# Conditional residual kernel: split-precision bias product, finer final-tile drain, reordered first loads and a restructured TensorE product loop

A Trainium2 kernel in raw Bass, reviewed for correctness before it was run.

## The reference

~~~python
import numpy as np
import jax
import jax.numpy as jnp
def _softmax(x, axis=-1):
    return jax.nn.softmax(x, axis=axis)
def _gelu(x):
    return jax.nn.gelu(x, approximate=True)
def _silu(x):
    return jax.nn.silu(x)
def _sigmoid(x):
    return jax.nn.sigmoid(x)
def _layernorm(x, axis=-1, eps=1e-05):
    m = jnp.mean(x, axis=axis, keepdims=True)
    v = jnp.var(x, axis=axis, keepdims=True)
    return (x - m) / jnp.sqrt(v + eps)
def _scatter_add(tgt, idx, src, axis=0):
    return tgt.at[idx].add(src)
def _segment_sum(src, seg, n):
    return jax.ops.segment_sum(src, seg, n)
kernel_name = 'mk_cond_resid_d1_seqx_r2_babfcd'
def setup_inputs(seed: int=0):
    np.random.seed(seed)
    _w = jnp.asarray
    def _rec_inputs():
        import jax
        import jax.numpy as jnp
        _rk = jax.random.key(seed)
        x = 4.136e-05 + 0.9999 * jax.random.normal(jax.random.fold_in(_rk, 1), (128, 128, 512), jnp.float32)
        _lenS = 128 - jax.random.randint(jax.random.fold_in(_rk, 7), (128,), 0, max(1, 128 // 4) + 1, jnp.int32)
        _lenS2 = 128 - jax.random.randint(jax.random.fold_in(_rk, 8), (128,), 0, max(1, 128 // 4) + 1, jnp.int32)
        cond_1024 = -0.00499425 + 1.0058 * jax.random.normal(jax.random.fold_in(_rk, 11), (128, 512), jnp.float32)
        return (x, cond_1024)
    x, cond_1024 = _rec_inputs()
    def _L0_cond_setup():
        import jax, jax.numpy as jnp
        import numpy as np
        B, N, D, C = (32, 128, 512, 512)
        key = jax.random.key(seed)
        k1, k2, k3, k4 = jax.random.split(key, 4)
        scale = 1.0 / np.sqrt(D)
        return {'encoded_utterance': jax.random.normal(k1, (B, D), dtype=jnp.float32), 'element_embeddings': jax.random.normal(k2, (B, N, D), dtype=jnp.float32), 'weight_matrix': jax.random.normal(k3, (2 * D, C), dtype=jnp.float32) * scale, 'W_proj': jax.random.normal(k4, (D, D), dtype=jnp.float32) * scale, 'b_proj': jnp.zeros((D,), dtype=jnp.float32)}
    _L0_cond_all = _L0_cond_setup()
    _L0_cond_in = {k: v for k, v in _L0_cond_all.items() if k in ('weight_matrix', 'W_proj', 'b_proj')}
    del _L0_cond_all
    return {'x': x, 'cond_1024': cond_1024, 'L0_cond_weight_matrix': _L0_cond_in['weight_matrix'], 'L0_cond_W_proj': _L0_cond_in['W_proj'], 'L0_cond_b_proj': _L0_cond_in['b_proj']}
def reference(x, cond_1024, L0_cond_weight_matrix, L0_cond_W_proj, L0_cond_b_proj):
    import jax
    import jax.numpy as jnp
    def _L0_cond_ref(encoded_utterance, element_embeddings, weight_matrix, W_proj, b_proj):
        import jax, jax.numpy as jnp
        import numpy as np
        B, N, D, C = (32, 128, 512, 512)
        u = jax.nn.gelu(encoded_utterance @ W_proj + b_proj, approximate=False)
        W_u, W_e = (weight_matrix[:D], weight_matrix[D:])
        logits = (u @ W_u)[:, None, :] + jnp.einsum('bnd,dc->bnc', element_embeddings, W_e)
        return logits
    x = x + _L0_cond_ref(cond_1024, x, L0_cond_weight_matrix, L0_cond_W_proj, L0_cond_b_proj)
    return x
_drawn_inputs = setup_inputs
def setup_inputs(seed=0):
    import zlib
    import numpy as np
    out = dict(_drawn_inputs(seed))
    spreads = {'L0_cond_b_proj': (0.0, 0.1)}
    factors = {}
    for name, (base, spread) in spreads.items():
        noise = np.random.default_rng([zlib.crc32(name.encode()), seed]).standard_normal(out[name].shape)
        drawn = base * np.exp(spread * noise) if base else spread * noise
        out[name] = jnp.asarray(drawn.astype(out[name].dtype))
    for name, factor in factors.items():
        out[name] = (out[name] * factor).astype(out[name].dtype)
    return out
~~~

## The kernel before

This version passed the check below.

~~~python
from contextlib import ExitStack
import concourse.bass as bass
from concourse import mybir
F32 = mybir.dt.float32
F32R = mybir.dt.float32r
BF16 = mybir.dt.bfloat16
ALU = mybir.AluOpType
ACT = mybir.ActivationFunctionType
P = 128
Q = 32
NQ = P // Q
TILES_PER_CHUNK = 2
CHUNKS_PER_GROUP = 4
N_RAW = 2
N_SPLIT = 4
N_BANKS = 4
N_STORE = 4
LEAD = 4
DIRECT = 2
WARM_UP = (5, 0, 1)
def build_cond_residual(nc, x, cond, weight_matrix, w_proj, b_proj, out):
    B, N, D = x.shape
    C = weight_matrix.shape[1]
    assert B == P and D == C == 4 * P
    NJ = D // P
    NM = B // Q
    T = TILES_PER_CHUNK
    G = CHUNKS_PER_GROUP * T
    TILE = NM * P
    CHUNKS = N // T
    PER_TURN = N_RAW * CHUNKS_PER_GROUP
    TURNS = CHUNKS // PER_TURN
    assert T == 2 and PER_TURN % N_SPLIT == 0 and PER_TURN == 2 * N_STORE and N_BANKS == N_SPLIT
    assert DIRECT == 2 and N_BANKS >= DIRECT + 2
    w_u_dram = weight_matrix[0:D, :].rearrange("(p j) c -> p j c", j=NJ)
    w_e_dram = weight_matrix[D:2 * D, :].rearrange("(p j) c -> p j c", j=NJ)
    w_proj_dram = w_proj.rearrange("(p j) c -> p j c", j=NJ)
    b_proj_dram = b_proj.rearrange("(p j) -> p j", j=NJ)
    x_dram = x.rearrange("(i m) n (q w) -> q i m n w", m=NM, q=NQ)
    with ExitStack() as ctx:
        def sb(name, shape, dt=F32):
            return ctx.enter_context(nc.sbuf_tensor(name, shape, dt))
        def sem(name):
            return ctx.enter_context(nc.semaphore(name))
        x_raw = [sb(f"x_raw{s}", [P, G * TILE]) for s in range(N_RAW)]
        x_t = [sb(f"x_t{s}", [P, T, NJ, B]) for s in range(N_SPLIT)]
        x_hi = [sb(f"x_hi{s}", [P, T, NJ, B], F32R) for s in range(N_SPLIT)]
        x_lo = [sb(f"x_lo{s}", [P, T, NJ, B], F32R) for s in range(N_SPLIT)]
        y = [sb(f"y{s}", [P, 2 * T, C]) for s in range(N_STORE)]
        w_e = sb("w_e", [P, NJ, C])
        w_hi = sb("w_hi", [P, NJ, C], F32R)
        w_lo = sb("w_lo", [P, NJ, C], F32R)
        w_proj_sb = sb("w_proj_sb", [P, NJ, C])
        w_u = sb("w_u", [P, NJ, C])
        b_proj_sb = sb("b_proj_sb", [P, NJ])
        cond_sb = sb("cond_sb", [B, D])
        cond_t = sb("cond_t", [P, NJ, B])
        u_t = sb("u_t", [P, NJ, B])
        bias = sb("bias", [P, C])
        ident = sb("ident", [P, P])
        zeros = sb("zeros", [P, C], BF16)
        scratch = sb("scratch", [P, 1])
        banks = [ctx.enter_context(nc.psum_tensor(f"banks{s}", [P, T, C], F32)) for s in range(N_BANKS)]
        direct_psum = [banks[DIRECT][:, t, :].rearrange("p (j b) -> p j b", j=NJ) for t in range(T)]
        cond_psum = banks[N_BANKS - 1][:, 1, :].rearrange("p (j b) -> p j b", j=NJ)
        h_psum = banks[N_BANKS - 1][:, 0, :].rearrange("p (e b) -> p e b", e=NJ)
        bias_psum = banks[N_BANKS - 1][:, 1, :]
        cond_loaded = sem("cond_loaded")
        w_proj_loaded = sem("w_proj_loaded")
        b_proj_loaded = sem("b_proj_loaded")
        w_e_loaded = [sem(f"w_e_loaded{j}") for j in range(NJ)]
        w_u_loaded = sem("w_u_loaded")
        direct_loaded = [sem(f"direct_loaded{n}") for n in range(3)]
        first_blocks_loaded = [sem(f"first_blocks_loaded{n}") for n in range(2)]
        x_loaded = [sem(f"x_loaded{s}") for s in range(N_RAW)]
        zeros_ready = sem("zeros_ready")
        scratch_written = sem("scratch_written")
        ident_zeroed = sem("ident_zeroed")
        ident_ready = sem("ident_ready")
        cond_flipped = sem("cond_flipped")
        cond_ready = sem("cond_ready")
        h_ready = sem("h_ready")
        u_ready = sem("u_ready")
        bias_summed = sem("bias_summed")
        bias_ready = sem("bias_ready")
        w_diag_ready = sem("w_diag_ready")
        w_hi_ready = [sem(f"w_hi_ready{j}") for j in range(NJ)]
        w_lo_ready = [sem(f"w_lo_ready{j}") for j in range(NJ)]
        direct_flipped = sem("direct_flipped")
        direct_hi_ready = sem("direct_hi_ready")
        direct_lo_ready = sem("direct_lo_ready")
        turned = sem("turned")
        hi_ready = sem("hi_ready")
        lo_ready = sem("lo_ready")
        multiplied = sem("multiplied")
        last_multiplied = sem("last_multiplied")
        evacuated = sem("evacuated")
        last_evacuated = sem("last_evacuated")
        stored = [sem(f"stored{s}") for s in range(N_STORE)]
        last_stored = sem("last_stored")
        block = ctx.enter_context(nc.Block())
        LOADS = NQ * 16
        def raw_block(slot, tile, count):
            return x_raw[slot][:, tile * TILE:(tile + count) * TILE].rearrange(
                "p (m n w) -> p m n w", m=NM, n=count)
        direct = x_raw[0][:, 0:DIRECT * T * TILE].rearrange("p (n d) -> p n d", n=DIRECT * T)
        @block.sync
        def _(sp):
            def load_x(slot, n, tile, count, loaded):
                for q in range(NQ):
                    sp.dma_start(raw_block(slot, tile, count)[Q * q:Q * (q + 1)],
                                 x_dram[q, :, :, bass.ds(n, count), :]).then_inc(loaded, 16)
            def store(slot, n):
                sp.dma_start(out[:, bass.ds(n, 2 * T), :], y[slot][:, :, :]).then_inc(stored[slot], 16)
            def load_direct(n, tile, count):
                sp.dma_start(direct[:, tile:tile + count, :], x[:, tile:tile + count, :]).then_inc(direct_loaded[n], 16)
            def load_w_e(j):
                sp.dma_start(w_e[:, j, :], w_e_dram[:, j, :]).then_inc(w_e_loaded[j], 16)
            load_direct(0, 0, 1)
            load_direct(1, 1, 1)
            for j in range(NJ):
                load_w_e(j)
            load_direct(2, T, T)
            sp.dma_start(cond_sb[:, :], cond).then_inc(cond_loaded, 16)
            sp.dma_start(w_proj_sb[:, :, :], w_proj_dram).then_inc(w_proj_loaded, 16)
            sp.dma_start(b_proj_sb[:, :], b_proj_dram).then_inc(b_proj_loaded, 16)
            load_x(0, DIRECT * T, DIRECT * T, T, first_blocks_loaded[0])
            sp.dma_start(w_u[:, :, :], w_u_dram).then_inc(w_u_loaded, 16)
            load_x(0, (DIRECT + 1) * T, (DIRECT + 1) * T, T, first_blocks_loaded[1])
            load_x(1, G, 0, G, x_loaded[1])
            def turn(it, first, last):
                for s in range(N_RAW):
                    chunk = it * PER_TURN + s * CHUNKS_PER_GROUP
                    if not last:
                        sp.wait_ge(turned, chunk + CHUNKS_PER_GROUP - DIRECT)
                        if first and s == 0:
                            sp.wait_ge(direct_flipped, DIRECT * T)
                        load_x(s, (chunk + PER_TURN) * T, 0, G, x_loaded[s])
                    if not (first and s == 0):
                        sp.wait_ge(evacuated, chunk)
                        store((2 * s - 1) % N_STORE, (chunk - 2) * T)
                    sp.wait_ge(evacuated, chunk + 2)
                    store(2 * s, chunk * T)
            turn(0, True, False)
            with sp.Fori(1, TURNS - 1) as it:
                turn(it, False, False)
            turn(TURNS - 1, False, True)
            sp.wait_ge(evacuated, CHUNKS - 1)
            sp.dma_start(out[:, N - 2 * T:N - T, :], y[N_STORE - 1][:, 0:T, :]).then_inc(last_stored, 16)
            for t in range(T):
                sp.wait_ge(last_evacuated, t + 1)
                sp.dma_start(out[:, N - T + t, :], y[N_STORE - 1][:, T + t, :]).then_inc(last_stored, 16)
            for s in range(N_STORE - 1):
                sp.wait_ge(stored[s], 16 * TURNS)
            sp.wait_ge(stored[N_STORE - 1], 16 * (TURNS - 1))
            sp.wait_ge(last_stored, 16 * (T + 1))
        @block.gpsimd
        def _(pool):
            pool.memset(ident[:, :], 0.0).then_inc(ident_zeroed, 1)
            pool.wait_ge(ident_zeroed, 1)
            pool.affine_select(out=ident[:, :], in_=ident[:, :], compare_op=ALU.not_equal, fill=1.0,
                               base=0, pattern=[[-1, P]], channel_multiplier=1).then_inc(ident_ready, 1)
            pool.wait_ge(ident_ready, 1)
            for j in range(NJ):
                pool.wait_ge(w_e_loaded[j], 16)
                diag = w_e[:, j, :].rearrange("p (a r) -> p a r", r=NJ)[:, :, j]
                pool.tensor_tensor(diag, diag, ident[:, :], ALU.add).then_inc(w_diag_ready, 1)
            def lo(chunk, s, first):
                pool.wait_ge(hi_ready, chunk + 1 - DIRECT)
                if not first:
                    pool.wait_ge(multiplied, chunk - N_SPLIT + 1)
                pool.tensor_tensor(x_lo[s][:, :, :, :], x_t[s][:, :, :, :], x_hi[s][:, :, :, :].bitcast(F32),
                                   ALU.subtract).then_inc(lo_ready, 1)
            for c in range(DIRECT, N_SPLIT):
                lo(c, c, True)
            with pool.Fori(1, CHUNKS // N_SPLIT) as it:
                for s in range(N_SPLIT):
                    lo(it * N_SPLIT + s, s, False)
        @block.scalar
        def _(act):
            def direct_hi(n):
                act.wait_ge(direct_flipped, n + 1)
                act.copy(x_hi[n // T][:, n % T, :, :], direct_psum[n % T]).then_inc(direct_hi_ready, 1)
            act.wait_ge(zeros_ready, 1)
            act.copy(scratch[:, :], zeros[:, 0:1]).then_inc(scratch_written, 1)
            for n in range(T):
                direct_hi(n)
            for j in range(1, NJ):
                act.wait_ge(w_diag_ready, j + 1)
                act.copy(w_hi[:, j, :], w_e[:, j, :]).then_inc(w_hi_ready[j], 1)
            for n in range(T, DIRECT * T):
                direct_hi(n)
            def hi(chunk, s, first):
                act.wait_ge(turned, chunk + 1 - DIRECT)
                if not first:
                    act.wait_ge(multiplied, chunk - N_SPLIT + 1)
                act.copy(x_hi[s][:, :, :, :], x_t[s][:, :, :, :]).then_inc(hi_ready, 1)
            hi(2, 2, True)
            act.wait_ge(h_ready, 1)
            act.wait_ge(b_proj_loaded, 16)
            for e in range(NJ):
                last = act.activation(u_t[:, e, :], h_psum[:, e, :], ACT.Gelu, bias=b_proj_sb[:, e:e + 1])
            last.then_inc(u_ready, 1)
            for c in range(3, N_SPLIT):
                hi(c, c, True)
            with act.Fori(1, CHUNKS // N_SPLIT) as it:
                for s in range(N_SPLIT):
                    hi(it * N_SPLIT + s, s, False)
        @block.vector
        def _(dve):
            def transpose(out_, in_):
                return dve.transpose(out_.rearrange("p j (i m) -> p m j i", m=NM),
                                     in_.rearrange("p m (k j) -> p m j k", k=Q))
            def transpose_chunk(chunk, c, raw, first):
                if not first:
                    dve.wait_ge(lo_ready, chunk - N_SPLIT + 1 - DIRECT)
                for t in range(T):
                    last = transpose(x_t[c % N_SPLIT][:, t, :, :], raw[:, :, t, :])
                last.then_inc(turned, 1)
            def evacuate(it, c, first):
                dve.wait_ge(multiplied, it * PER_TURN + c + 1)
                if c % 2 == 0 and not first:
                    dve.wait_ge(stored[c // 2], 16 * it)
                dve.tensor_tensor(y[c // 2][:, c % 2 * T:(c % 2 + 1) * T, :], banks[c % N_BANKS][:, :, :],
                                  bias[:, :].unsqueeze(1).to_broadcast([P, T, C]), ALU.add).then_inc(evacuated, 1)
            dve.memset(zeros[:, :], 0.0).then_inc(zeros_ready, 1)
            def direct_lo(n):
                dve.wait_ge(direct_hi_ready, n + 1)
                dve.tensor_tensor(x_lo[n // T][:, n % T, :, :], direct_psum[n % T],
                                  x_hi[n // T][:, n % T, :, :].bitcast(F32), ALU.subtract).then_inc(direct_lo_ready, 1)
            dve.wait_ge(w_diag_ready, 1)
            dve.tensor_copy(w_hi[:, 0, :], w_e[:, 0, :]).then_inc(w_hi_ready[0], 1)
            for n in range(T):
                direct_lo(n)
            for j in range(NJ):
                dve.wait_ge(w_hi_ready[j], 1)
                dve.tensor_tensor(w_lo[:, j, :], w_e[:, j, :], w_hi[:, j, :].bitcast(F32),
                                  ALU.subtract).then_inc(w_lo_ready[j], 1)
            for n in range(T, DIRECT * T):
                direct_lo(n)
            dve.wait_ge(cond_flipped, 1)
            dve.tensor_copy(cond_t[:, :, :], cond_psum).then_inc(cond_ready, 1)
            for c in range(DIRECT, LEAD + 1):
                if c < N_SPLIT:
                    dve.wait_ge(first_blocks_loaded[c - DIRECT], LOADS)
                    transpose_chunk(c, c, raw_block(0, c * T, T), True)
                else:
                    dve.wait_ge(x_loaded[1], LOADS)
                    transpose_chunk(c, c, raw_block(1, 0, G)[:, :, 0:T, :], True)
            dve.wait_ge(bias_summed, 1)
            dve.tensor_copy(bias[:, :], bias_psum).then_inc(bias_ready, 1)
            dve.wait_ge(bias_ready, 1)
            def turn(it, first, last):
                for c in range(PER_TURN):
                    ahead = c + LEAD
                    if not (last and ahead >= PER_TURN) and not (first and ahead <= LEAD):
                        group, at = divmod(ahead % PER_TURN, CHUNKS_PER_GROUP)
                        if at == 0:
                            dve.wait_ge(x_loaded[group], (it + 1) * LOADS)
                        raw = raw_block(group, 0, G)[:, :, at * T:(at + 1) * T, :]
                        transpose_chunk(it * PER_TURN + ahead, ahead % PER_TURN, raw, first and ahead < N_SPLIT + DIRECT)
                    if not (last and c == PER_TURN - 1):
                        evacuate(it, c, first)
            turn(0, True, False)
            with dve.Fori(1, TURNS - 1) as it:
                turn(it, False, False)
            turn(TURNS - 1, False, True)
            for t in range(T):
                dve.wait_ge(last_multiplied, t + 1)
                dve.tensor_tensor(y[N_STORE - 1][:, T + t, :], banks[N_BANKS - 1][:, t, :], bias[:, :],
                                  ALU.add).then_inc(last_evacuated, 1)
        @block.tensor
        def _(pe):
            def warm_up(n):
                for _ in range(n):
                    pe.matmul(banks[N_BANKS - 1][:, 0, :], zeros[:, 0:P], zeros[:, :], start=True, stop=True)
            def flip(psum, rows, done):
                for j in range(NJ):
                    last = pe.transpose(psum[:, j, :], rows.rearrange("b (p j) -> b j p", j=NJ)[:, j, :], ident[:, :])
                last.then_inc(done, 1)
            pe.wait_ge(zeros_ready, 1)
            pe.wait_ge(ident_ready, 1)
            for t in range(T):
                warm_up(WARM_UP[t])
                pe.wait_ge(direct_loaded[t], 16)
                flip(direct_psum[t], direct[:, t, :], direct_flipped)
            def product(bank, a, b, j, first=False, last=False):
                return pe.matmul(bank, a[:, j, :], b[:, j, :], start=first, stop=last)
            warm_up(WARM_UP[T])
            for j in range(NJ + 1):
                if j < NJ:
                    pe.wait_ge(w_hi_ready[j], 1)
                    for t in range(T):
                        if j == 0:
                            pe.wait_ge(direct_hi_ready, t + 1)
                        product(banks[0][:, t, :], x_hi[0][:, t], w_hi, j, first=(j == 0))
                    for t in range(T):
                        if j == 0:
                            pe.wait_ge(direct_lo_ready, t + 1)
                        product(banks[0][:, t, :], x_lo[0][:, t], w_hi, j)
                if j > 0:
                    pe.wait_ge(w_lo_ready[j - 1], 1)
                    for t in range(T):
                        last = product(banks[0][:, t, :], x_hi[0][:, t], w_lo, j - 1, last=(j == NJ))
                if j == NJ - 2:
                    pe.wait_ge(direct_loaded[2], 16)
                    for t in range(T):
                        flip(direct_psum[t], direct[:, T + t, :], direct_flipped)
            last.then_inc(multiplied, 1)
            pe.wait_ge(cond_loaded, 16)
            flip(cond_psum, cond_sb[:, :], cond_flipped)
            def products(chunk, s, first, by_tile=False):
                if isinstance(chunk, int) and chunk < DIRECT:
                    pe.wait_ge(direct_lo_ready, DIRECT * T)
                else:
                    pe.wait_ge(lo_ready, chunk + 1 - DIRECT)
                if not first:
                    pe.wait_ge(evacuated, chunk - N_BANKS + 1)
                for t in range(T):
                    if first and s == N_BANKS - 1 and t == 1:
                        pe.wait_ge(bias_ready, 1)
                    for j in range(NJ):
                        product(banks[s][:, t, :], x_hi[s][:, t], w_hi, j, first=(j == 0))
                        product(banks[s][:, t, :], x_hi[s][:, t], w_lo, j)
                        last = product(banks[s][:, t, :], x_lo[s][:, t], w_hi, j, last=(j == NJ - 1))
                    if by_tile:
                        last.then_inc(last_multiplied, 1)
                if not by_tile:
                    last.then_inc(multiplied, 1)
            products(1, 1, True)
            pe.wait_ge(cond_ready, 1)
            pe.wait_ge(w_proj_loaded, 16)
            w_proj_cols = w_proj_sb[:, :, :].rearrange("p j (d e) -> p j e d", e=NJ)
            for e in range(NJ):
                for j in range(NJ):
                    last = pe.matmul(h_psum[:, e, :], w_proj_cols[:, j, e, :], cond_t[:, j, :],
                                     start=(j == 0), stop=(j == NJ - 1))
            last.then_inc(h_ready, 1)
            products(2, 2, True)
            pe.wait_ge(u_ready, 1)
            pe.wait_ge(w_u_loaded, 16)
            for e in range(NJ):
                last = pe.matmul(bias_psum, u_t[:, e, :], w_u[:, e, :], start=(e == 0), stop=(e == NJ - 1))
            last.then_inc(bias_summed, 1)
            products(3, 3, True)
            with pe.Fori(1, CHUNKS // N_SPLIT - 1) as it:
                for s in range(N_SPLIT):
                    products(it * N_SPLIT + s, s, False)
            for c in range(CHUNKS - N_SPLIT, CHUNKS):
                products(c, c % N_SPLIT, False, by_tile=(c == CHUNKS - 1))
_INS = ["x", "cond_1024", "L0_cond_weight_matrix", "L0_cond_W_proj", "L0_cond_b_proj"]
def kernel(**inputs):
    import numpy as np
    import concourse.bacc as bacc
    from concourse.bass_utils import run_bass_kernel_spmd
    nc = bacc.Bacc("TRN2", target_bir_lowering=False, num_devices=1)
    arrays, args = {}, []
    for name in _INS:
        a = np.ascontiguousarray(inputs[name])
        arrays[f"in_{name}"] = a
        args.append(nc.dram_tensor(f"in_{name}", a.shape, mybir.dt.from_np(a.dtype), kind="ExternalInput").ap())
    out = nc.dram_tensor("out", inputs["x"].shape, F32, kind="ExternalOutput").ap()
    build_cond_residual(nc, *args, out)
    result = run_bass_kernel_spmd(nc, [arrays], core_ids=[0])
    return result.results[0]["out"]
~~~

## The change

The change shortens the head and tail of the kernel. The bias product `u @ W_u` moves from plain fp32 matmuls to the three-pass float32r hi/lo scheme already used for the main product, with ScalarE making the hi parts and VectorE the lo parts. The first `w_e` slice is loaded ahead of the direct tiles, and the warm-up matmuls are redistributed. At the end, the last tile is multiplied, evacuated and stored as two column halves listed in `PIECES`, so that the first half drains while the second is still being computed.

~~~diff
--- before.py
+++ after.py
@@ -16,9 +16,9 @@
 N_BANKS = 4
 N_STORE = 4
 LEAD = 4
 DIRECT = 2
-WARM_UP = (5, 0, 1)
+WARM_UP = (6, 0, 0)
 def build_cond_residual(nc, x, cond, weight_matrix, w_proj, b_proj, out):
     B, N, D = x.shape
     C = weight_matrix.shape[1]
     assert B == P and D == C == 4 * P
@@ -30,8 +30,9 @@
     CHUNKS = N // T
     PER_TURN = N_RAW * CHUNKS_PER_GROUP
     TURNS = CHUNKS // PER_TURN
     assert T == 2 and PER_TURN % N_SPLIT == 0 and PER_TURN == 2 * N_STORE and N_BANKS == N_SPLIT
+    PIECES = [(t, slice(0, C)) for t in range(T - 1)] + [(T - 1, slice(0, C // 2)), (T - 1, slice(C // 2, C))]
     assert DIRECT == 2 and N_BANKS >= DIRECT + 2
     w_u_dram = weight_matrix[0:D, :].rearrange("(p j) c -> p j c", j=NJ)
     w_e_dram = weight_matrix[D:2 * D, :].rearrange("(p j) c -> p j c", j=NJ)
     w_proj_dram = w_proj.rearrange("(p j) c -> p j c", j=NJ)
@@ -54,9 +55,13 @@
         w_u = sb("w_u", [P, NJ, C])
         b_proj_sb = sb("b_proj_sb", [P, NJ])
         cond_sb = sb("cond_sb", [B, D])
         cond_t = sb("cond_t", [P, NJ, B])
+        w_u_hi = sb("w_u_hi", [P, NJ, C], F32R)
+        w_u_lo = sb("w_u_lo", [P, NJ, C], F32R)
         u_t = sb("u_t", [P, NJ, B])
+        u_hi = sb("u_hi", [P, NJ, B], F32R)
+        u_lo = sb("u_lo", [P, NJ, B], F32R)
         bias = sb("bias", [P, C])
         ident = sb("ident", [P, P])
         zeros = sb("zeros", [P, C], BF16)
         scratch = sb("scratch", [P, 1])
@@ -80,8 +85,12 @@
         cond_flipped = sem("cond_flipped")
         cond_ready = sem("cond_ready")
         h_ready = sem("h_ready")
         u_ready = sem("u_ready")
+        u_hi_ready = sem("u_hi_ready")
+        u_lo_ready = sem("u_lo_ready")
+        w_u_hi_ready = sem("w_u_hi_ready")
+        w_u_lo_ready = sem("w_u_lo_ready")
         bias_summed = sem("bias_summed")
         bias_ready = sem("bias_ready")
         w_diag_ready = sem("w_diag_ready")
         w_hi_ready = [sem(f"w_hi_ready{j}") for j in range(NJ)]
@@ -115,11 +124,12 @@
             def load_direct(n, tile, count):
                 sp.dma_start(direct[:, tile:tile + count, :], x[:, tile:tile + count, :]).then_inc(direct_loaded[n], 16)
             def load_w_e(j):
                 sp.dma_start(w_e[:, j, :], w_e_dram[:, j, :]).then_inc(w_e_loaded[j], 16)
+            load_w_e(0)
             load_direct(0, 0, 1)
             load_direct(1, 1, 1)
-            for j in range(NJ):
+            for j in range(1, NJ):
                 load_w_e(j)
             load_direct(2, T, T)
             sp.dma_start(cond_sb[:, :], cond).then_inc(cond_loaded, 16)
             sp.dma_start(w_proj_sb[:, :, :], w_proj_dram).then_inc(w_proj_loaded, 16)
@@ -146,15 +156,15 @@
                 turn(it, False, False)
             turn(TURNS - 1, False, True)
             sp.wait_ge(evacuated, CHUNKS - 1)
             sp.dma_start(out[:, N - 2 * T:N - T, :], y[N_STORE - 1][:, 0:T, :]).then_inc(last_stored, 16)
-            for t in range(T):
-                sp.wait_ge(last_evacuated, t + 1)
-                sp.dma_start(out[:, N - T + t, :], y[N_STORE - 1][:, T + t, :]).then_inc(last_stored, 16)
+            for n, (t, cols) in enumerate(PIECES):
+                sp.wait_ge(last_evacuated, n + 1)
+                sp.dma_start(out[:, N - T + t, cols], y[N_STORE - 1][:, T + t, cols]).then_inc(last_stored, 16)
             for s in range(N_STORE - 1):
                 sp.wait_ge(stored[s], 16 * TURNS)
             sp.wait_ge(stored[N_STORE - 1], 16 * (TURNS - 1))
-            sp.wait_ge(last_stored, 16 * (T + 1))
+            sp.wait_ge(last_stored, 16 * (1 + len(PIECES)))
         @block.gpsimd
         def _(pool):
             pool.memset(ident[:, :], 0.0).then_inc(ident_zeroed, 1)
             pool.wait_ge(ident_zeroed, 1)
@@ -195,13 +205,17 @@
                 if not first:
                     act.wait_ge(multiplied, chunk - N_SPLIT + 1)
                 act.copy(x_hi[s][:, :, :, :], x_t[s][:, :, :, :]).then_inc(hi_ready, 1)
             hi(2, 2, True)
+            act.wait_ge(w_u_loaded, 16)
+            act.copy(w_u_hi[:, :, :], w_u[:, :, :]).then_inc(w_u_hi_ready, 1)
             act.wait_ge(h_ready, 1)
             act.wait_ge(b_proj_loaded, 16)
             for e in range(NJ):
                 last = act.activation(u_t[:, e, :], h_psum[:, e, :], ACT.Gelu, bias=b_proj_sb[:, e:e + 1])
             last.then_inc(u_ready, 1)
+            act.wait_ge(u_ready, 1)
+            act.copy(u_hi[:, :, :], u_t[:, :, :]).then_inc(u_hi_ready, 1)
             for c in range(3, N_SPLIT):
                 hi(c, c, True)
             with act.Fori(1, CHUNKS // N_SPLIT) as it:
                 for s in range(N_SPLIT):
@@ -244,10 +258,16 @@
                 if c < N_SPLIT:
                     dve.wait_ge(first_blocks_loaded[c - DIRECT], LOADS)
                     transpose_chunk(c, c, raw_block(0, c * T, T), True)
                 else:
+                    dve.wait_ge(w_u_hi_ready, 1)
+                    dve.tensor_tensor(w_u_lo[:, :, :], w_u[:, :, :], w_u_hi[:, :, :].bitcast(F32),
+                                      ALU.subtract).then_inc(w_u_lo_ready, 1)
                     dve.wait_ge(x_loaded[1], LOADS)
                     transpose_chunk(c, c, raw_block(1, 0, G)[:, :, 0:T, :], True)
+            dve.wait_ge(u_hi_ready, 1)
+            dve.tensor_tensor(u_lo[:, :, :], u_t[:, :, :], u_hi[:, :, :].bitcast(F32),
+                              ALU.subtract).then_inc(u_lo_ready, 1)
             dve.wait_ge(bias_summed, 1)
             dve.tensor_copy(bias[:, :], bias_psum).then_inc(bias_ready, 1)
             dve.wait_ge(bias_ready, 1)
             def turn(it, first, last):
@@ -264,11 +284,11 @@
             turn(0, True, False)
             with dve.Fori(1, TURNS - 1) as it:
                 turn(it, False, False)
             turn(TURNS - 1, False, True)
-            for t in range(T):
-                dve.wait_ge(last_multiplied, t + 1)
-                dve.tensor_tensor(y[N_STORE - 1][:, T + t, :], banks[N_BANKS - 1][:, t, :], bias[:, :],
+            for n, (t, cols) in enumerate(PIECES):
+                dve.wait_ge(last_multiplied, n + 1)
+                dve.tensor_tensor(y[N_STORE - 1][:, T + t, cols], banks[N_BANKS - 1][:, t, cols], bias[:, cols],
                                   ALU.add).then_inc(last_evacuated, 1)
         @block.tensor
         def _(pe):
             def warm_up(n):
@@ -308,47 +328,58 @@
                         flip(direct_psum[t], direct[:, T + t, :], direct_flipped)
             last.then_inc(multiplied, 1)
             pe.wait_ge(cond_loaded, 16)
             flip(cond_psum, cond_sb[:, :], cond_flipped)
-            def products(chunk, s, first, by_tile=False):
-                if isinstance(chunk, int) and chunk < DIRECT:
-                    pe.wait_ge(direct_lo_ready, DIRECT * T)
-                else:
-                    pe.wait_ge(lo_ready, chunk + 1 - DIRECT)
-                if not first:
-                    pe.wait_ge(evacuated, chunk - N_BANKS + 1)
+            def three_passes(bank, a_hi, a_lo, b_hi, b_lo, cols=slice(0, C)):
+                for j in range(NJ):
+                    pe.matmul(bank, a_hi[:, j, :], b_hi[:, j, cols], start=(j == 0), stop=False)
+                    pe.matmul(bank, a_hi[:, j, :], b_lo[:, j, cols], start=False, stop=False)
+                    last = pe.matmul(bank, a_lo[:, j, :], b_hi[:, j, cols], start=False, stop=(j == NJ - 1))
+                return last
+            def products(s):
                 for t in range(T):
-                    if first and s == N_BANKS - 1 and t == 1:
-                        pe.wait_ge(bias_ready, 1)
-                    for j in range(NJ):
-                        product(banks[s][:, t, :], x_hi[s][:, t], w_hi, j, first=(j == 0))
-                        product(banks[s][:, t, :], x_hi[s][:, t], w_lo, j)
-                        last = product(banks[s][:, t, :], x_lo[s][:, t], w_hi, j, last=(j == NJ - 1))
-                    if by_tile:
-                        last.then_inc(last_multiplied, 1)
-                if not by_tile:
-                    last.then_inc(multiplied, 1)
-            products(1, 1, True)
+                    yield three_passes(banks[s][:, t, :], x_hi[s][:, t], x_lo[s][:, t], w_hi, w_lo)
+            pe.wait_ge(direct_lo_ready, DIRECT * T)
+            *_, last = products(1)
+            last.then_inc(multiplied, 1)
             pe.wait_ge(cond_ready, 1)
             pe.wait_ge(w_proj_loaded, 16)
             w_proj_cols = w_proj_sb[:, :, :].rearrange("p j (d e) -> p j e d", e=NJ)
             for e in range(NJ):
                 for j in range(NJ):
                     last = pe.matmul(h_psum[:, e, :], w_proj_cols[:, j, e, :], cond_t[:, j, :],
                                      start=(j == 0), stop=(j == NJ - 1))
             last.then_inc(h_ready, 1)
-            products(2, 2, True)
-            pe.wait_ge(u_ready, 1)
-            pe.wait_ge(w_u_loaded, 16)
-            for e in range(NJ):
-                last = pe.matmul(bias_psum, u_t[:, e, :], w_u[:, e, :], start=(e == 0), stop=(e == NJ - 1))
-            last.then_inc(bias_summed, 1)
-            products(3, 3, True)
+            pe.wait_ge(lo_ready, 1)
+            *_, last = products(2)
+            last.then_inc(multiplied, 1)
+            pe.wait_ge(w_u_hi_ready, 1)
+            pe.wait_ge(w_u_lo_ready, 1)
+            pe.wait_ge(u_hi_ready, 1)
+            pe.wait_ge(u_lo_ready, 1)
+            three_passes(bias_psum, u_hi, u_lo, w_u_hi, w_u_lo).then_inc(bias_summed, 1)
+            pe.wait_ge(lo_ready, 2)
+            for t, last in enumerate(products(3)):
+                if t == 0:
+                    pe.wait_ge(bias_ready, 1)
+            last.then_inc(multiplied, 1)
             with pe.Fori(1, CHUNKS // N_SPLIT - 1) as it:
                 for s in range(N_SPLIT):
-                    products(it * N_SPLIT + s, s, False)
-            for c in range(CHUNKS - N_SPLIT, CHUNKS):
-                products(c, c % N_SPLIT, False, by_tile=(c == CHUNKS - 1))
+                    pe.wait_ge(lo_ready, it * N_SPLIT + s + 1 - DIRECT)
+                    pe.wait_ge(evacuated, it * N_SPLIT + s + 1 - N_BANKS)
+                    *_, last = products(s)
+                    last.then_inc(multiplied, 1)
+            for c in range(CHUNKS - N_SPLIT, CHUNKS - 1):
+                pe.wait_ge(lo_ready, c + 1 - DIRECT)
+                pe.wait_ge(evacuated, c + 1 - N_BANKS)
+                *_, last = products(c % N_SPLIT)
+                last.then_inc(multiplied, 1)
+            pe.wait_ge(lo_ready, CHUNKS - DIRECT)
+            pe.wait_ge(evacuated, CHUNKS - N_BANKS)
+            s = N_SPLIT - 1
+            for t, cols in PIECES:
+                three_passes(banks[s][:, t, cols], x_hi[s][:, t], x_lo[s][:, t], w_hi, w_lo,
+                             cols).then_inc(last_multiplied, 1)
 _INS = ["x", "cond_1024", "L0_cond_weight_matrix", "L0_cond_W_proj", "L0_cond_b_proj"]
 def kernel(**inputs):
     import numpy as np
     import concourse.bacc as bacc
~~~

## The check

The check is the build for the chip, then a run in the instruction-level simulator with its race detector on. The run must end, and the outputs must be finite and agree with the reference within bounds. The ways it can end:

A. it passes
B. a data race: two accesses to the same memory (SBUF, PSUM or DRAM) that nothing orders, a PSUM bank conflict among them
C. a semaphore race: a wait that different increments can meet, or an increment or clear that is not ordered with a wait and can change what the wait sees
D. deadlock or hang: instructions wait on each other for ever, whether the build finds the cycle, the simulator stops, or the run times out
E. NaN or inf turns up in an output or on the way
F. wrong values: finite, but they differ from the reference by more than the check allows
G. a read of memory that was never written or still holds another tile's data, or an access out of bounds
H. the build refuses the kernel: no space, an operand or instruction that the hardware rules do not allow, or a check of the builder such as low-precision accumulation
I. the chip stops the program with an error

## The review, before the run

**Final pieces (least trusted).** `PIECES` is `[(0, 0:512), (1, 0:256), (1, 256:512)]`. `banks[3]` is `[P, 2, 512]` fp32, so each `t` is exactly one 2 KiB PSUM bank. Pieces 1 and 2 are therefore two halves of the same bank on all 128 partitions.

TensorE runs `three_passes(...).then_inc(last_multiplied, 1)` for the pieces back to back, with no wait between them. When piece 1 finishes, `last_multiplied` becomes 2. VectorE passes `dve.wait_ge(last_multiplied, n + 1)` with n = 1 and reads `banks[3][:, 1, 0:256]`. TensorE is meanwhile issuing the 12 matmuls of piece 2 into `banks[3][:, 1, 256:512]`.

Nothing orders that read against those writes. The bytes are disjoint and the bank is not. The PSUM page of the Trainium skill says a TensorE write and a VectorE read in one bank and quadrant collide even at disjoint columns, and must be guarded by bank.

The first matmul of piece 2 also has `start=True`, whose zero region is the whole bank. It clears only bits, so the finished sums of piece 1 survive and the values would be right in a model without collisions.

The old tail split by `t`, hence by bank, and was clean. Elsewhere the code keeps to banks: `direct_lo` waits for `direct_hi_ready` before reading the bank ScalarE read. `products(3)` waits for `bias_ready` before entering bank `t = 1`.

**Tail counts.** `last_evacuated` gets three increments against waits 1, 2, 3. `last_stored` gets 1 + 3 DMAs, 64, against `16 * (1 + len(PIECES))` = 64. Safe.

**Bias chain.**
- ScalarE waits `w_u_loaded` before writing `w_u_hi`. VectorE reads `w_u` and `w_u_hi` after `w_u_hi_ready`, which also covers the load.
- The four Gelu activations end in `u_ready`. ScalarE waits for it before `u_hi`, and VectorE waits for `u_hi_ready` before `u_lo`. TensorE waits for all four hi/lo semaphores. Safe.
- `bias_psum` shares its bank with `cond_psum`; TensorE's earlier `cond_ready` wait covers VectorE's read. `h_psum` is read by Gelu before `u_hi_ready`, so `products(3)` at t = 0 is ordered.

**Generator `products`.** `enumerate(products(3))` emits t = 0, then the `bias_ready` wait, then t = 1. `*_, last = products(s)` consumes both tiles and keeps the second. Issue order matches the old function.

**Deadlock.** VectorE's wait for `w_u_hi_ready` needs `turned` ≥ 1 (given by chunk 2) and a load issued before any SP wait. `u_hi_ready` needs `h_ready`, which needs `cond_ready`, set before the transposes. `u_lo_ready` leads to `bias_summed`, then `bias_ready`. ScalarE's `hi(3)` follows `u_hi` and needs only `turned` ≥ 2. No cycle.

**Loop counts.** In the PE loop `lo_ready` waits for `it*4+s-1` and `evacuated` for `it*4+s-3`, as before. The last chunk waits for 62 and 60, also as before. `multiplied` reaches 63; VectorE needs up to 63 and ScalarE up to 60.

**Bank 2 reuse.** The wait `direct_lo_ready, DIRECT * T` still precedes `products(1)` and so covers `products(2)` over `direct_psum`.

**Loads and warm-up.** Moving `load_w_e(0)` first changes no semaphore. Six warm-ups write `banks[3][:, 0]`, later overwritten by the `h` product with `start=True`.

**Space and operands.** The additions are 8 + 8 + 2 + 2 = 20 KiB per partition, about 182 KiB in total, under 208. Operands are float32r on both sides, as in the main product, with widths 512 and 256.

**Numerics.** The three-pass bias keeps all but the lo·lo term; the main product already passes with it.

The remaining doubt is whether the detector tracks PSUM by bank or by byte. By byte, the kernel would pass.

A 24%, B 66%, C 2%, D 2%, E 1%, F 1%, G 1%, H 2%, I 1%.

Forecast: B.

## The result

The version failed with a data race.

~~~text
PsumBankConflict: PSUM bank conflict (core 0): DVE READ(banks3) and the earlier PE WRITE(banks3) both use PSUM bank 7, partitions 0-31, and nothing orders them: the earlier instruction is PE instruction #1602 and engine DVE is only synchronized with PE instructions through #1590. Two engines may not access one 2048-byte PSUM bank within the same 32-partition quadrant at the same time, reads included and whether or not their bytes overlap (here partitions 0-127 on PE and 0-127 on DVE): the bank is one single-ported RAM per partition and the hardware does not arbitrate. On trn2 the NEFF runs to completion and NRT reports TRAINIUM_NC_ERROR_TYPE_PSUM_COLLISION (NRT_EXEC_COMPLETED_WITH_ERR, code 1004), a colliding read can return corrupted data and a colliding Activation or DVE write is mostly dropped; measured for every pairing of a PE write, an Activation read or write and a DVE read or write in one block, clean across quadrants and across banks. Order the two with a semaphore wait, or put them on different banks. (neuron-cc's scheduler fences such pairs, in a pass concourse does not run; Tile serializes the accesses to each PSUM bank.)
Prior Instruction I-936 :  PE Matmult out=[dt.float32@banks3_set+768:[[1024, 128], [1, 256]]] in=[dt.float32r@w_hi_set+1792:[[2048, 128], [1, 256]], dt.float32r@x_lo3_set+896:[[1024, 128], [1, 128]]] start_tensor_calc=False stop_tensor_calc=True tile_size=(128, 128) tile_position=(0, 0)  update:S[last_multiplied]++1
Current Instruction I-515 : DVE TensorTensor wait:S[last_multiplied]>=2 out=[dt.float32@y3_set+1536:[[2048, 128], [1, 256]]] in=[dt.float32@banks3_set+512:[[1024, 128], [1, 256]], dt.float32@bias_set:[[512, 128], [1, 256]]] op=AluOpType.add  update:S[last_evacuated]++1
~~~

## The repair

A later version passed the same check. Against the failing version:

~~~diff
--- before.py
+++ after.py
@@ -66,6 +66,7 @@
         zeros = sb("zeros", [P, C], BF16)
         scratch = sb("scratch", [P, 1])
         banks = [ctx.enter_context(nc.psum_tensor(f"banks{s}", [P, T, C], F32)) for s in range(N_BANKS)]
+        piece_psum = [banks[N_BANKS - 1][:, t, cols] for t, cols in PIECES[:T]] + [banks[0][:, 0, PIECES[T][1]]]
         direct_psum = [banks[DIRECT][:, t, :].rearrange("p (j b) -> p j b", j=NJ) for t in range(T)]
         cond_psum = banks[N_BANKS - 1][:, 1, :].rearrange("p (j b) -> p j b", j=NJ)
         h_psum = banks[N_BANKS - 1][:, 0, :].rearrange("p (e b) -> p e b", e=NJ)
@@ -287,7 +288,7 @@
             turn(TURNS - 1, False, True)
             for n, (t, cols) in enumerate(PIECES):
                 dve.wait_ge(last_multiplied, n + 1)
-                dve.tensor_tensor(y[N_STORE - 1][:, T + t, cols], banks[N_BANKS - 1][:, t, cols], bias[:, cols],
+                dve.tensor_tensor(y[N_STORE - 1][:, T + t, cols], piece_psum[n], bias[:, cols],
                                   ALU.add).then_inc(last_evacuated, 1)
         @block.tensor
         def _(pe):
@@ -376,8 +377,10 @@
             pe.wait_ge(lo_ready, CHUNKS - DIRECT)
             pe.wait_ge(evacuated, CHUNKS - N_BANKS)
             s = N_SPLIT - 1
-            for t, cols in PIECES:
-                three_passes(banks[s][:, t, cols], x_hi[s][:, t], x_lo[s][:, t], w_hi, w_lo,
+            for n, (t, cols) in enumerate(PIECES):
+                if n == T:
+                    pe.wait_ge(evacuated, CHUNKS - N_BANKS + 1)
+                three_passes(piece_psum[n], x_hi[s][:, t], x_lo[s][:, t], w_hi, w_lo,
                              cols).then_inc(last_multiplied, 1)
 _INS = ["x", "cond_1024", "L0_cond_weight_matrix", "L0_cond_W_proj", "L0_cond_b_proj"]
 def kernel(**inputs):
~~~

## Which parts matter

Each of these was run through the same check:

- only the part of the repair at lines 69 to 69 (from `direct_psum = [banks[DIRECT][:, t, :].rearrange("p (j b) -> p j b", j=`) of the failing version: failed with a data race, as before
- the repair without its part at lines 290 to 290 (from `dve.tensor_tensor(y[N_STORE - 1][:, T + t, cols], banks[N_BANKS - 1][:`) of the failing version: gave wrong values ("output 0 (128, 128, 512): relative error 8.027e-02 (under 2e-2 is asked for); farthest at (52, 127, 452): -6.2826008796691895 for 2.3553194999694824")
- the repair without its part at lines 379 to 380 (from `for t, cols in PIECES:`) of the failing version: failed with a data race, as before

## Why

**The fault.** Each tile of `banks[3]` is `C` = 512 fp32, which is 2048 bytes or one PSUM bank. The eight tiles of `banks` fill eight banks, so `banks[3][:, 1, :]` is the bank the tool calls 7. `PIECES` has three entries: all of tile 0, then columns 0:256 and 256:512 of tile 1. The last two pieces therefore share bank 7.

On TensorE the loop `for t, cols in PIECES:` issues the three products with no wait between them. Each product only ends in `.then_inc(last_multiplied, 1)`.

1. Piece 1 finishes and `last_multiplied` becomes 2.
2. VectorE passes `dve.wait_ge(last_multiplied, n + 1)` with n = 1 and may read `banks[3][:, 1, 0:256]`.
3. TensorE goes on to piece 2, writing `banks[3][:, 1, 256:512]`, and nothing makes either engine wait for the other.

The message fits this. The VectorE instruction waits for `S[last_multiplied]>=2` and reads at `banks3_set+512`, which is tile 1, column 0. The matmul writes `banks3_set+768`, which is tile 1, column 256. Its operands at `w_hi_set+1792` (3·512 + 256) and `x_lo3_set+896` (512 + 3·128) make it the j = 3, lo·hi matmul, the last of piece 2. VectorE is synchronized through PE #1590 and the conflict is with #1602. The gap of 12 is `NJ` = 4 times three passes, exactly piece 2.

Piece 0 is safe because it lies in bank 6. Piece 2 is read only at `last_multiplied` 3, after all matmuls.

**The repair.** `piece_psum` puts the third piece in `banks[0][:, 0, 256:512]`, bank 0. While VectorE reads bank 7, TensorE writes bank 0. This is a cure, since the two engines no longer share a bank.

- The changed `three_passes(piece_psum[n], ...)` moves the write. Without the part at 379 to 380, TensorE still writes bank 7 and the race returns.
- The changed VectorE operand makes the reader follow. Without the part at 290 no conflict is reported, but VectorE reads the upper half of bank 7, which piece 2 no longer writes. It holds the product of chunk 59, the last earlier chunk with c % 4 = 3. The reported worst element (52, 127, 452) is in the last tile, columns 256:512, as this predicts.
- The definition of `piece_psum` alone changes no instruction, and that run fails as before.
- `pe.wait_ge(evacuated, CHUNKS - N_BANKS + 1)` is 61. `banks[0]` last held chunk 60, and its evacuation is the 61st. The wait of 60 already there covers chunks up to 59 only. By the code, dropping the new wait would let TensorE write bank 0 with nothing ordering it after the read of chunk 60. That variant alone was not run.

**Unrelated.** The hi/lo bias product, the order of the `w_e` loads, the `WARM_UP` counts, the generator `products` and the half-width stores are unchanged in the version that passes.

**Not settled.** Whether the failing version's values would have been right without the conflict was not run. An alternative that keeps piece 2 in bank 7, with TensorE waiting for `last_evacuated` 2, was not run either. By the code it would order the pair, at the price of the overlap the split was made for.

## On a chip

Yes, it would do harm if the read and the matmuls overlap in time: the run completes with error 1004 and the colliding VectorE read can return wrong values for the first half of the last tile. This rests on the tool message and on the Trainium skill's page "PSUM — Partial Sum Buffer", which reports the TensorE-write and VectorE-read pairing measured on trn2, disjoint columns included. No run above was on a chip.

## The review in hindsight

The review named the right place and letter. The step that decided it was laying `PIECES` over the banks: "Pieces 1 and 2 are therefore two halves of the same bank on all 128 partitions." It then set the VectorE release at `last_multiplied` 2 against the 12 matmuls of piece 2 that follow with no wait. The tool's instruction numbers, 1590 and 1602, show the same 12.

It also separated bytes from banks. It noted that `start=True` of piece 2 clears only bits, so the finished sums of piece 1 would survive. That kept it from calling the fault wrong values.

The areas it cleared, such as the bias chain, the loop counts, the tail counts and the space, stand unchanged in the version that passed.

Its one open doubt was whether the detector works by bank or by byte. The message answers it: "whether or not their bytes overlap". No real flaw is found in the argument.

## What to carry to other kernels

When a tile is cut finer so that one engine drains a part while TensorE computes the next, map every part to its 2 KiB PSUM bank, not only to its columns. Two parts in one bank and quadrant need a wait between the reader and the next writer, or the next part needs another bank. If a part moves to another bank, move the reader with it, since otherwise it reads old sums. Also count the wait that shows the new bank's last contents have been evacuated.
